# A change to a kernel

A Trainium2 kernel in Tile. Each change is traced through the code before it is run; then its result is given, and at the end why.

## The inputs

The reference program's inputs, by name, type and shape:

~~~text
x: float32 [625, 1024]
src: int32 [20625]
dst: int32 [20625]
edge_type_8: int32 [20625]
L0_gnn_weight: float32 [8, 1024, 1024]
L0_gnn_root: float32 [1024, 1024]
L0_gnn_bias: float32 [1024]
L0_gnn_w_gate: float32 [2048, 1024]
L0_gnn_b_gate: float32 [1024]
L0_ffn_weight_int8: int8 [1024, 1024]
L0_ffn_weight_scale: float32 [1024, 1]
L0_ffn_bias: float32 [1024]
L1_gnn_W: float32 [1024, 1024]
L1_gnn_b: float32 [1024]
L1_ffn_router_w: float32 [1024, 8]
L1_ffn_w1: float32 [8, 1024, 256]
L1_ffn_b1: float32 [8, 256]
L1_ffn_w2: float32 [8, 256, 1024]
L1_ffn_b2: float32 [8, 1024]
L1_ffn_sw1: float32 [1024, 256]
L1_ffn_sb1: float32 [256]
L1_ffn_sw2: float32 [256, 1024]
L1_ffn_sb2: float32 [1024]
~~~

## The kernel

This version passes the check below. Parts that the changes do not touch are left out, as marked.

~~~python
from contextlib import ExitStack
import concourse.bass as bass
import concourse.tile as tile
from concourse import mybir
from concourse.masks import make_identity
from concourse._compat import with_exitstack
F32 = mybir.dt.float32
BF16 = mybir.dt.bfloat16
F32R = mybir.dt.float32r
I32 = mybir.dt.int32
I8 = mybir.dt.int8
AF = mybir.ActivationFunctionType
ALU = mybir.AluOpType
AX = mybir.AxisListType
PSUM = bass.MemoryType.PSUM
DRAM = bass.MemoryType.DRAM
N = 625
D = 1024
P = 125
P16 = 112
NT = N // P
KD = D // 128
HC = 512
R = 8
E = 20625
ET = E // P
LIMIT = 4095
PAIRS = ((0, 1), (2, 3))
EG = 11
BEFORE = 4096.0
YB = 8
NE = 8
NL = 3
F = 256
CAP = 196
CP = CAP // 2
EPS = 1e-5
MAGIC = 12582912.0
NN = N * N
ZC = 509
COLS = 48 * ZC
# ... lines 42 to 73 left out
):
    nc = tc.nc
    const = ctx.enter_context(tc.tile_pool(name="const", bufs=1))
    keep = ctx.enter_context(tc.tile_pool(name="keep", bufs=1))
    small = ctx.enter_context(tc.tile_pool(name="small", bufs=4))
    dram = ctx.enter_context(tc.tile_pool(name="dram", bufs=1, space=DRAM))
    ps_mm = ctx.enter_context(tc.tile_pool(name="ps_mm", bufs=4, space=PSUM))
    ps_tr = ctx.enter_context(tc.tile_pool(name="ps_tr", bufs=2, space=PSUM))
    ps_sm = ctx.enter_context(tc.tile_pool(name="ps_sm", bufs=2, space=PSUM))
    wts = ctx.enter_context(tc.tile_pool(name="wts", bufs=4))
    def after(d, earlier):
        for e in earlier:
            tc.add_manual_dep(
                d.ins,
                e.ins.name,
                mybir.DependencyInfo(mybir.DependencyClass.Sync, mybir.DependencyReason.DATA),
                reason="memory that indices choose",
            )
    def behind(d, earlier):
        tc.add_manual_dep(
            d.ins,
            earlier.ins.name,
            mybir.DependencyInfo(mybir.DependencyClass.NoSync, mybir.DependencyReason.DATA),
            reason="issue order",
        )
    def mm_tile():
        return ps_mm.tile([128, HC], F32, tag="mm", name="mm")
    queued = []
    def in_order(d):
        if queued:
            behind(d, queued[-1])
        queued.append(d)
        return d
    def spread(queue, o, i):
        return [queue.dma_start(o[a:b], i[a:b]) for a, b in ((0, P16), (P16, P))]
    def row_tile(pool, v, tag, queue=nc.sync):
        t = pool.tile([P, v.shape[0]], F32, tag=tag, name=tag)
        spread(queue, t, bass.AP(tensor=v.tensor, offset=v.offset, ap=[[0, P], [1, v.shape[0]]]))
        return t
    def w_chunk(pool, w, k0, c0, nk=4, cols=HC, chain=False):
        t = pool.tile([128, nk, cols], F32, tag="w", name="w")
        d = nc.sync.dma_start(
            t,
            w[k0 * 128 : (k0 + nk) * 128, c0 : c0 + cols].rearrange("(k p) n -> p k n", p=128),
        )
        if pool is wts or chain:
            in_order(d)
        return t
    def rsqrt(y, v, shape):
        s = small.tile(shape, F32, tag="rq_s", name="rq_s")
        nc.scalar.activation(s, v, AF.Sqrt)
        y0 = small.tile(shape, F32, tag="rq_y", name="rq_y")
        nc.vector.reciprocal(y0, s)
        t = small.tile(shape, F32, tag="rq_t", name="rq_t")
        nc.vector.tensor_mul(t, v, y0)
        nc.vector.tensor_mul(t, t, y0)
        nc.vector.tensor_scalar(t, t, -0.5, 1.5, op0=ALU.mult, op1=ALU.add)
        nc.vector.tensor_mul(y, y0, t)
    def ln_stats(mean_rstd, v):
        st = small.tile([P, 2, 6], F32, tag="ln_st", name="ln_st")
        for c in range(2):
            nc.vector.bn_stats(st[:, c, :], v[:, c * HC : (c + 1) * HC])
        mv = small.tile([P, 2], F32, tag="ln_mv", name="ln_mv")
        nc.vector.bn_aggr(mv, st.rearrange("p a b -> p (a b)"))
        nc.vector.tensor_copy(mean_rstd[:, 0:1], mv[:, 0:1])
        ve = small.tile([P, 1], F32, tag="ln_ve", name="ln_ve")
        nc.vector.tensor_scalar_add(ve, mv[:, 1:2], EPS)
        rsqrt(mean_rstd[:, 1:2], ve, [P, 1])
    def ln_apply(o, v, mean_rstd):
        return nc.vector.tensor_scalar(
            o, v, mean_rstd[:, 0:1], mean_rstd[:, 1:2], op0=ALU.subtract, op1=ALU.mult
        )
    def layernorm(o, v):
        mr = small.tile([P, 2], F32, tag="ln_mr", name="ln_mr")
        ln_stats(mr, v)
        return ln_apply(o, v, mr)
    def transposed(oT, c0, v, n, evacuate=None):
        for g in range(KD // 4):
            ps = ps_tr.tile([128, 4, 128], F32, tag="tr", name="tr")
            for k in range(4):
                f = (4 * g + k) * 128
                last = nc.tensor.transpose(ps[:, k, :n], v[:, f : f + 128], ident[:n, :n])
            o = oT[:, 4 * g : 4 * g + 4, c0 : c0 + n]
            if evacuate is None:
                nc.scalar.copy(o, ps[:, :, :n])
            else:
                evacuate(o, ps[:, :, :n])
        return last
    ident = const.tile([128, 128], F32, name="ident")
    make_identity(nc, ident)
    ones = const.tile([P, P], F32, name="ones")
    nc.vector.memset(ones, 1.0)
    ones_r = const.tile([P, 2], F32R, name="ones_r")
    nc.vector.tensor_copy(ones_r, ones[:, :2])
    tri = const.tile([P, P], F32, name="tri")
    nc.gpsimd.affine_select(
        tri, ones, pattern=[[1, P]], compare_op=ALU.is_gt, fill=0.0, base=0, channel_multiplier=-1
    )
    xT = keep.tile([128, KD, N], F32, name="xT")
    X = [keep.tile([P, D], F32, name=f"X{t}") for t in range(NT)]
    mr0 = [keep.tile([P, 2], F32, name=f"mr{t}") for t in range(NT)]
    rc = keep.tile([P, R, NT], F32, name="rc")
    deg = keep.tile([P, NT], F32, name="deg")
    btot_flat = keep.tile([128, NT * N], F32, name="btot")
    btot = btot_flat[:P, :].rearrange("p (k n) -> p k n", k=NT)
    tokens = dram.tile([N + 2 * CP, D], F32, name="tokens")
    total = dram.tile([N + 2 * CP, D], F32, name="total")
    key_rows = dram.tile([ET, P], F32, name="key_rows")
    convs = ctx.enter_context(ExitStack())
    yp = convs.enter_context(tc.tile_pool(name="yp", bufs=YB))
    units = ctx.enter_context(ExitStack())
    tp = units.enter_context(tc.tile_pool(name="tp", bufs=1))
    rows = units.enter_context(tc.tile_pool(name="rows", bufs=1))
    up = units.enter_context(tc.tile_pool(name="up", bufs=2))
    edges = ctx.enter_context(ExitStack())
    ep = edges.enter_context(tc.tile_pool(name="ep", bufs=1))
    ew = edges.enter_context(tc.tile_pool(name="ew", bufs=2))
    pe_last = None
    posted = []
    group = []
    counting = iter(())
    def on_pe(f, *args, **flags):
        nonlocal pe_last
        if pe_last is None:
            pe_last = f(*args, **flags)
        else:
            with tc.issue_after(pe_last.ins):
                pe_last = f(*args, **flags)
    def load_x(t):
        for d in spread(nc.sync, X[t], x[t * P : (t + 1) * P, :]):
            in_order(d)
    def weight_block(w, i, h):
        return w_chunk(wts, w, 4 * i, h * HC)
    load_x(NT - 1)
    root_w = [[weight_block(root, 0, 0), None], [None, None]]
    load_x(0)
    root_w[1][0] = weight_block(root, 1, 0)
    load_x(1)
    for i in range(2):
        root_w[i][1] = weight_block(root, i, 1)
    for t in range(2, NT - 1):
        load_x(t)
    if not exact:
        raw = ep.tile([P, 3, ET], I32, name="raw")
        for i, v in enumerate((src, dst, etype)):
            spread(nc.scalar, raw[:, i, :], v.rearrange("(p t) -> p t", p=P))
        zero = ep.tile([128, ZC], F32, name="zero")
        nc.vector.memset(zero, 0.0)
        table_rows = table.rearrange("(p c z) o -> p c (z o)", p=128, z=ZC)
        group = []
        def clear_table(c):
            group.append(
                in_order(
                    nc.sync.dma_start(
                        table_rows[:, c : c + 12, :], zero[:, None, :].to_broadcast([128, 12, ZC])
                    )
                )
            )
        clear_table(0)
        clear_table(12)
        fl = ep.tile([P, 3, ET], F32, name="fl")
        key = ep.tile([P, ET], F32, name="key")
        keyT = ep.tile([128, 2, P], F32, name="keyT")
        def make_keys():
            nc.vector.tensor_copy(fl, raw)
            nc.vector.scalar_tensor_tensor(
                key, fl[:, 0, :], float(N), fl[:, 1, :], op0=ALU.mult, op1=ALU.add
            )
            nc.vector.scalar_tensor_tensor(
                key, fl[:, 2, :], float(NN), key, op0=ALU.mult, op1=ALU.add
            )
            ps = ps_tr.tile([128, 4, 128], F32, tag="tr", name="tr")
            for i, n in enumerate((128, ET - 128)):
                nc.tensor.transpose(ps[:n, i, :P], key[:, i * 128 : i * 128 + n], ident[:P, :P])
                nc.vector.tensor_copy(keyT[:n, i, :], ps[:n, i, :P])
                for a, b in ((0, n // 16 * 16), (n // 16 * 16, n)):
                    if a < b:
                        nc.scalar.dma_start(key_rows[i * 128 + a : i * 128 + b, :], keyT[a:b, i, :])
        spare = ep.tile([P, EG], F32, name="spare")
        nc.gpsimd.iota(
            spare,
            pattern=[[P, EG]],
# ... lines 256 to 260 left out
        WM = (2 * EG - 1) * P
        wm = ep.tile([P, WM], F32, name="wm")
        nc.gpsimd.memset(wm, 1.0)
        nc.gpsimd.affine_select(
            wm,
            wm,
# ... lines 267 to 272 left out
        hits = ep.tile([P, ET], F32, name="hits")
        idx = ep.tile([P, ET], I32, name="idx")
        def count_edges():
            nonlocal group
            group_ = group
            last_sent = []
            for g in range(ET // EG):
                kr = ew.tile([P, EG * P], F32, tag="kr", name="kr")
                rows_g = key_rows[g * EG : (g + 1) * EG, :]
                d = nc.gpsimd.dma_start(
                    kr, bass.AP(tensor=rows_g.tensor, offset=rows_g.offset, ap=[[0, P], [1, EG * P]])
                )
                if g >= 3:
                    behind(d, last_sent[g - 3])
                for j in range(EG):
                    c = g * EG + j
                    junk = ep.tile([P, EG * P], F32, tag="junk", name="junk")
                    d = nc.vector.scalar_tensor_tensor(
                        junk,
                        kr,
                        key[:, c : c + 1],
                        wm[:, (EG - 1 - j) * P : (2 * EG - 1 - j) * P],
                        op0=ALU.is_equal,
                        op1=ALU.mult,
                        accum_out=hits[:, c : c + 1],
                    )
                    if posted:
                        behind(d, posted[-1])
                    yield
                s = slice(g * EG, (g + 1) * EG)
                first = ew.tile([P, EG], F32, tag="first", name="first")
                nc.vector.tensor_scalar(first, hits[:, s], BEFORE - 0.5, None, op0=ALU.is_lt)
                dd = ew.tile([P, EG], F32, tag="dd", name="dd")
                nc.vector.tensor_sub(dd, key[:, s], spare)
                nc.vector.tensor_mul(dd, dd, first)
                nc.vector.tensor_add(idx[:, s], dd, spare)
                sent = []
                for j in range(EG):
                    c = g * EG + j
                    d = nc.gpsimd.indirect_dma_start(
                        out=table,
                        out_offset=bass.IndirectOffsetOnAxis(ap=idx[:, c : c + 1], axis=0),
                        in_=hits[:, c : c + 1],
                        in_offset=None,
                        compute_op=ALU.add,
                    )
                    for other in sent:
                        tc.declare_no_dep(d.ins, other.ins, reason="keys of a group differ")
                    after(d, group_)
                    sent.append(d)
                group_ = sent
                last_sent.append(sent[-1])
            group = group_
    rel_b_row = row_tile(rows, rel_b, "row", nc.scalar)
    b_gate_row = row_tile(rows, b_gate, "row2", nc.scalar)
    sums = btot_flat[:, : 3 * len(PAIRS) * 4 * P].rearrange("p (s k n) -> p s k n", k=4, n=P)
    def block(t, i):
        return xT[:, 4 * i : 4 * i + 4, t * P : (t + 1) * P]
    def post(d):
        posted.append(d)
    def combine_rows(p):
        t0, t1 = PAIRS[p]
        s1, s2, s4 = (sums[:, 3 * p + i] for i in range(3))
        nc.vector.tensor_add(s1, block(t1, 0), block(t1, 1))
        nc.vector.tensor_sub(s2, s1, block(t0, 0))
        nc.vector.tensor_sub(block(t1, 0), block(t0, 0), block(t1, 0))
        post(nc.vector.tensor_sub(s4, block(t0, 1), s2))
    def combine_weights(b):
        t1, t2, t4 = (tp.tile([128, 4, HC], F32, tag=f"t{i}", name=f"t{i}") for i in (1, 2, 4))
        for o, v, w in ((t1, b[0][1], b[0][0]), (t2, b[1][1], t1), (t4, b[1][0], t2)):
            d = nc.vector.tensor_sub(o, v, w)
            if posted:
                behind(d, posted[-1])
        return t1, t2, t4
    def quarter(ps, lhs, rhs, start=True, stop=True):
        for k in range(4):
            last = nc.tensor.matmul(
                ps[:P, :], lhs[:, k], rhs[:, k], start=(start and k == 0), stop=(stop and k == 3)
            )
        return last
    paced = 0
    def go_on():
        nonlocal paced
        paced += 1
        for _ in range(2 if paced % 6 == 0 else 1):
            next(counting, None)
    def tile_alone(b, put, h):
        ps = mm_tile()
        for i in range(2):
            on_pe(quarter, ps, block(NT - 1, i), b[i][h], i == 0, i == 1)
            go_on()
        nc.scalar.copy(put(NT - 1, h), ps[:P, :])
    def tile_pair(b, ts, put, p, between=()):
        t0, t1 = PAIRS[p]
        s1, s2, s4 = (sums[:, 3 * p + i] for i in range(3))
        steps = iter(between)
        def product(lhs, rhs):
            ps = mm_tile()
            on_pe(quarter, ps, lhs, rhs)
            for f in next(steps, ()):
                f()
            go_on()
            return ps[:P, :]
        p1, u2, u3 = (up.tile([P, HC], F32, tag=f"u{i}", name=f"u{i}") for i in range(3))
        ps = product(block(t0, 0), b[0][0])
        nc.scalar.copy(p1, ps)
        ps = product(s2, ts[1])
        post(nc.vector.tensor_add(u2, ps, p1))
        ps = product(block(t0, 1), b[1][0])
        post(nc.vector.tensor_add(put(t0, 0), ps, p1))
        ps = product(block(t1, 0), b[0][1])
        post(nc.vector.tensor_add(u3, ps, u2))
        ps = product(s1, ts[0])
        post(nc.vector.tensor_add(put(t1, 1), ps, u3))
        post(nc.vector.tensor_add(u2, ps, u2))
        ps = product(block(t1, 1), ts[2])
        post(nc.vector.tensor_add(put(t1, 0), ps, u3))
        ps = product(s4, b[1][1])
        post(nc.vector.tensor_add(put(t0, 1), ps, u2))
    def last_weight(b):
        nc.vector.tensor_sub(b[0][1], b[1][1], b[0][1])
    def normed_tile(t):
        ln_stats(mr0[t], X[t])
        ln_apply(X[t], X[t], mr0[t])
    def turned_tile(t):
        on_pe(transposed, xT, t * P, X[t], P)
    def put_root(t, h):
        return X[t][:, h * HC : (h + 1) * HC]
    normed_tile(NT - 1)
    turned_tile(NT - 1)
    normed_tile(0)
    if not exact:
        make_keys()
    normed_tile(1)
    tile_alone(root_w, put_root, 0)
    turned_tile(0)
    turned_tile(1)
    combine_rows(0)
    root_t = combine_weights(root_w)
    tile_alone(root_w, put_root, 1)
    last_weight(root_w)
    for t in range(2, NT - 1):
        normed_tile(t)
    tile_pair(
        root_w, root_t, put_root, 0,
        [(), (), (), (), (lambda: turned_tile(2),), (lambda: turned_tile(3), lambda: combine_rows(1))],
    )
    tile_pair(root_w, root_t, put_root, 1)
    for t in range(NT):
        nc.vector.tensor_add(X[t], X[t], rel_b_row)
    ydram = [dram.tile([P, NT, D], F32, name=f"yd{r}") for r in range(R)]
    held = {}
    GATE_X = R
    def unit(r):
        nonlocal counting
        w = rel_w[r] if r < R else w_gate[D:]
        b = [[None, None], [None, None]]
        for h in range(2):
            for i in range(2):
                b[i][h] = weight_block(w, i, h)
                if r == 0 and not exact and i == 1:
                    clear_table(24 + 12 * h)
        if r == 0 and not exact:
            counting = count_edges()
        ys = {}
        def put(t, h):
            if t not in ys:
                ys[t] = yp.tile([P, D], F32, tag="y", name="y")
            return ys[t][:, h * HC : (h + 1) * HC]
        def send(ts):
            for t in ts:
                if r == GATE_X:
                    nc.vector.tensor_add(ys[t], ys[t], b_gate_row)
                if r < R - 1:
                    spread(nc.scalar, ydram[r][:, t, :], ys[t])
                elif r == GATE_X:
                    spread(nc.scalar, gate_x[:, t, :], ys[t])
        ts = combine_weights(b)
        for h in range(2):
            tile_alone(b, put, h)
        last_weight(b)
        send((NT - 1,))
        for p in range(len(PAIRS)):
            tile_pair(b, ts, put, p)
            send(PAIRS[p])
        held[r] = ys
    gate_x = dram.tile([P, NT, D], F32, name="gate_x")
    for r in (*range(R - 1), GATE_X, R - 1):
        unit(r)
    for _ in counting:
        pass
    act_last = nc.scalar.copy(rc[:, 0, :], ident[:P, :NT])
    edges.close()
    units.close()
    counts = table[: R * NN, :].rearrange("(r s d) o -> r s (d o)", r=R, s=N)
    bp = convs.enter_context(tc.tile_pool(name="bp", bufs=2))
    crp = convs.enter_context(tc.tile_pool(name="crp", bufs=1))
    hp = convs.enter_context(tc.tile_pool(name="hp", bufs=7))
    def apply_counts(r, h, a, y, pool):
        hs = slice(h * HC, (h + 1) * HC)
        if h == 0:
            one = (ones_r if a.dtype == F32R else ones)[:, :2]
            crow = pool.tile([1, N], F32, tag="crow", name="crow")
            for c0, c1 in ((0, 376), (375, N)):
                cn = ps_sm.tile([128, HC], F32, tag="sm", name="cn")
                for k in range(NT):
                    nc.tensor.matmul(
                        cn[:2, : c1 - c0], one, a[:, k, c0:c1], start=(k == 0), stop=(k == NT - 1)
                    )
                nc.vector.tensor_scalar_max(crow[:, c0:c1], cn[:1, : c1 - c0], 1.0)
        for t in range(NT):
            ps = mm_tile()
            for k in range(NT):
                lhs = a[:, k, t * P : (t + 1) * P]
                for part in y[k]:
                    last = nc.tensor.matmul(
                        ps[:P, :],
                        lhs,
                        part,
                        start=(k == 0 and part is y[k][0]),
                        stop=(k == NT - 1 and part is y[k][-1]),
                    )
            if h == 0 and t == 0:
                ct = ps_tr.tile([128, 4, 128], F32, tag="tr", name="tr")
                for j in range(NT):
                    nc.tensor.matmul(
                        ct[:P, 0, j : j + 1], crow[:, j * P : (j + 1) * P], ones[:1, :1]
                    )
                nc.vector.reciprocal(rc[:, r, :], ct[:P, 0, :NT])
            added = nc.vector.scalar_tensor_tensor(
                X[t][:, hs],
                ps[:P, :],
                rc[:, r, t : t + 1],
                X[t][:, hs],
                op0=ALU.mult,
                op1=ALU.add,
            )
        return last, added
    counted = {}
    def count_tiles(r):
        return counts[r].rearrange("(k p) d -> p k d", p=P)
    for r in range(R):
        for a, b in ((0, P16), (P16, P)):
            d = nc.gpsimd.dma_start(
                btot[a:b], count_tiles(r)[a:b], **({"accum_op": ALU.add} if r else {})
            )
            after(d, group)
    def load_counts(r):
        counted[r] = bp.tile([P, NT, N], F32 if exact else F32R, tag="b", name="b")
        for d in spread(nc.sync, counted[r].bitcast(F32), count_tiles(r)):
            after(in_order(d), group)
    def load_y(r, ks):
        for k in ks:
            y = yp.tile([P, D], F32, tag="y", name="y")
            for d in spread(nc.sync, y, ydram[r][:, k, :]):
                in_order(d)
            held.setdefault(r, {})[k] = y
    def use_counts(r):
        for h in range(2):
            halves = []
            for k in range(NT):
                y = held[r][k][:, h * HC : (h + 1) * HC]
                if exact:
                    halves.append([y])
                    continue
                hi = hp.tile([P, HC], F32R, tag="hi", name="hi")
                behind(nc.scalar.copy(hi, y), act_last)
                lo = hp.tile([P, HC], F32R, tag="lo", name="lo")
                nc.vector.tensor_sub(lo, y, hi.bitcast(F32))
                halves.append([lo, hi])
            with tc.issue_after(pe_last.ins):
                last, added = apply_counts(r, h, counted[r], halves, crp)
        return last, added
    order = [R - 1, *range(R - 1)]
    load_counts(order[0])
    load_counts(order[1])
    gate_w = [[weight_block(w_gate, i, h) for i in range(2)] for h in range(2)]
    for n, r in enumerate(order):
        if n + 1 < R:
            load_y(order[n + 1], range(YB - NT))
        pe_last, added = use_counts(r)
        if n + 1 < R:
            load_y(order[n + 1], range(YB - NT, NT))
        if n + 2 < R:
            load_counts(order[n + 2])
    convs.close()
    late = ctx.enter_context(tc.tile_pool(name="late", bufs=4))
    work = ctx.enter_context(tc.tile_pool(name="work", bufs=2))
    mp = ctx.enter_context(tc.tile_pool(name="mp", bufs=1))
    tail = ctx.enter_context(ExitStack())
    cp = tail.enter_context(tc.tile_pool(name="cp", bufs=1))
    gated = tail.enter_context(ExitStack())
    gp = gated.enter_context(tc.tile_pool(name="gp", bufs=1))
    def flat_tile(dt=F32):
        return gp.tile([128, NT * D], dt, tag="flat", name="flat")
    flat = flat_tile()
    uT = flat[:, : KD * N].rearrange("p (k n) -> p k n", k=KD)
    th, gx = [], []
    for t in range(NT):
        transposed(uT, t * P, X[t], P)
        th_flat = gp.tile([128, D], F32, name=f"th{t}")
        th.append(th_flat[:P, :])
        nc.scalar.activation(th[t], X[t], AF.Tanh)
        for d in spread(nc.sync, X[t], x[t * P : (t + 1) * P, :]):
            in_order(d)
    for t in range(NT):
        xn = work.tile([P, D], F32, tag="xn", name="xn")
        ln_apply(xn, X[t], mr0[t])
        nc.vector.tensor_sub(th[t], th[t], xn)
        nc.gpsimd.tensor_add(X[t], X[t], xn)
    def gate(t, h):
        hs = slice(h * HC, (h + 1) * HC)
        ps = mm_tile()
        for i in range(2):
            for k in range(4):
                last = nc.tensor.matmul(
                    ps[:P, :],
                    uT[:, 4 * i + k, t * P : (t + 1) * P],
                    gate_w[h][i][:, k, :],
                    start=(i == 0 and k == 0),
                    stop=(i == 1 and k == 3),
                )
        z = work.tile([P, HC], F32, tag="z", name="z")
        nc.vector.tensor_add(z, ps[:P, :], gx[t][:, hs])
        nc.vector.tensor_mul(z, z, th[t][:, hs])
        added = nc.vector.tensor_add(X[t][:, hs], z, X[t][:, hs])
        return last, added
    def raw_chunk():
        return late.tile([128, 4, HC], F32, tag="w", name="w").rearrange("p a b -> p (a b)")
# ... lines 602 to 609 left out
    for k in range(KD):
        nc.gpsimd.tensor_copy(wb[k // 4][:, k % 4, :], w8[:, k, :])
    q_bias_row = row_tile(work, q_bias, "row")
    am = gp.tile([P, NT], F32, name="am")
    dis = cp.tile([P, NT], F32, name="dis")
    for t in range(NT):
        gx_t = work.tile([P, D], F32, tag="gx", name="gx")
        for d in spread(nc.sync, gx_t, gate_x[:, t, :]):
            in_order(d)
        gx.append(gx_t)
        for h in range(2):
            with tc.issue_after(pe_last.ins):
                pe_last, added = gate(t, h)
        if t == 1:
            behind(nc.vector.tensor_reduce(deg, btot, AX.X, ALU.add), added)
            dm = small.tile([P, 1], F32, tag="dm", name="dm")
            nc.vector.tensor_reduce(dm, deg, AX.X, ALU.max)
            deg1 = cp.tile([P, NT], F32, name="deg1")
            nc.vector.tensor_scalar_add(deg1, deg, 1.0)
            rsqrt(dis, deg1, [P, NT])
            for k in range(NT):
                nc.vector.tensor_add(
                    btot[:, k, k * P : (k + 1) * P], btot[:, k, k * P : (k + 1) * P], ident[:P, :P]
                )
        if t == 3 and not exact:
            ps = ps_sm.tile([128, HC], F32, tag="sm", name="dmT")
            with tc.issue_after(pe_last.ins):
                pe_last = nc.tensor.transpose(ps[:P, :P], dm.to_broadcast([P, P]), ident[:P, :P])
            nc.vector.tensor_reduce(dmi, ps[:P, :P], AX.X, ALU.max)
        xq = th[t]
        layernorm(xq, X[t])
        nc.vector.tensor_reduce(am[:, t : t + 1], xq, AX.X, ALU.max, apply_absolute_value=True)
        if t < NT - 1:
            transposed(xT, t * P, xq, P)
            nc.gpsimd.tensor_add(X[t], X[t], q_bias_row)
    aT = cp.tile([P, NT * N], F32 if exact else F32R, tag="aT", name="aT")
    aT = aT.rearrange("p (k n) -> p k n", k=NT)
    with tc.issue_after(pe_last.ins):
        for k in range(NT):
            for j0, j1 in ((0, 4), (4, NT)):
                ps = ps_tr.tile([128, 4, 128], F32, tag="tr", name="tr")
                for j in range(j0, j1):
                    nc.tensor.transpose(
                        ps[:P, j - j0, :P], btot[:, k, j * P : (j + 1) * P], ident[:P, :P]
                    )
                nc.scalar.copy(aT[:, j0:j1, k * P : (k + 1) * P], ps[:P, : j1 - j0, :P])
        transposed(xT, (NT - 1) * P, th[NT - 1], P)
    am1 = small.tile([P, 1], F32, tag="am1", name="am1")
    nc.vector.tensor_reduce(am1, am, AX.X, ALU.max)
    ps = ps_sm.tile([128, HC], F32, tag="sm", name="amT")
    pe_last = nc.tensor.transpose(ps[:, :P], am1.to_broadcast([P, 128]), ident[:P, :P])
    xs_scale = small.tile([128, 1], F32, tag="xs_scale", name="xs_scale")
    nc.vector.tensor_reduce(xs_scale, ps[:, :P], AX.X, ALU.max)
    nc.vector.tensor_scalar(xs_scale, xs_scale, 1.0 / 127.0, EPS, op0=ALU.mult, op1=ALU.max)
    inv = small.tile([128, 1], F32, tag="inv", name="inv")
    nc.vector.reciprocal(inv, xs_scale)
    q_flat = btot_flat.bitcast(BF16)[:, : KD * N]
    qT = q_flat.rearrange("p (k n) -> p k n", k=KD)
    dve_last = []
    def in_turn(d):
        if dve_last:
            behind(d, dve_last[-1])
        dve_last.append(d)
    def quantize(t):
        v = xT[:, :, t * P : (t + 1) * P]
        in_turn(nc.vector.tensor_scalar(v, v, inv, MAGIC, op0=ALU.mult, op1=ALU.add))
        q = qT[:, :, t * P : (t + 1) * P]
        nc.vector.tensor_scalar(q, v, MAGIC - 128.0, MAGIC, op0=ALU.max, op1=ALU.subtract)
        in_turn(nc.vector.tensor_scalar_min(q, q, 127.0))
        if t == NT - 1:
            in_turn(nc.vector.tensor_add(X[t], X[t], q_bias_row))
    q_scale_row = row_tile(work, q_scale, "row")
    gcn_b_row = row_tile(work, gcn_b, "row")
# ... lines 683 to 685 left out
    if not exact:
        los = [late.tile([128, 2 * D], F32R, tag="w", name="w") for _ in range((NT + 1) // 2)]
        for t in range(NT):
            parts[t].append(los[t // 2][:P, t % 2 * D : (t % 2 + 1) * D])
    def quantized(t):
        for h in range(2):
# ... lines 692 to 701 left out
            z = work.tile([P, HC], F32, tag="z", name="z")
# ... lines 703 to 710 left out
    def columns(t):
        transposed(xT, t * P, th[t], P)
        for h in range(2):
# ... lines 714 to 723 left out
            z = work.tile([P, HC], F32, tag="z", name="z")
# ... lines 725 to 739 left out
    def rows_of(t, h, ps, ks):
        for k in ks:
            for part in parts[k]:
                last = nc.tensor.matmul(
                    ps[:P, :],
                    aT[:, k, t * P : (t + 1) * P],
                    part[:, h * HC : (h + 1) * HC],
                    start=(k == 0 and part is parts[k][0]),
                    stop=(k == NT - 1 and part is parts[k][-1]),
                )
        return last
    rw = mp.tile([128, KD, NE], F32, name="rw")
    nc.scalar.dma_start(rw, router_w.rearrange("(k p) e -> p k e", p=128))
    b1_sb = mp.tile([128, NE, 2], F32, name="b1_sb")
    nc.scalar.dma_start(b1_sb, b1)
    sb1_sb = mp.tile([128, 2], F32, name="sb1_sb")
    nc.scalar.dma_start(sb1_sb, sb1)
    zrow = work.tile([P, D], F32, tag="xn", name="xn")[:CP, :]
# ... lines 758 to 762 left out
    def iota(t, pattern, base, channel):
        nc.gpsimd.iota(
            t,
            pattern=pattern,
            base=base,
            channel_multiplier=channel,
            allow_small_or_imprecise_dtypes=True,
        )
        return t
    io8 = iota(mp.tile([P, NT, NE], F32, name="io8"), [[0, NT], [1, NE]], -NE, 0)
    io_cap = iota(mp.tile([P, CAP], F32, name="io_cap"), [[1, CAP]], 0, 0)
    io_tok = iota(mp.tile([P, NT, NE], F32, name="io_tok"), [[P, NT], [0, NE]], 0, 1)
    io_free = iota(mp.tile([CP, 2, NE], F32, name="io_free"), [[CP, 2], [0, NE]], N, 1)
    digits = mp.tile([P, NT, 2], BF16, name="digits")
    iota(digits[:, :, 0], [[1, NT]], 0, 0)
    iota(digits[:, :, 1], [[0, NT]], 0, 1)
    ones_b = mp.tile([P, P], BF16, name="ones_b")
    nc.gpsimd.tensor_copy(ones_b, ones)
    tri_b = mp.tile([P, P], BF16, name="tri_b")
    nc.gpsimd.tensor_copy(tri_b, tri)
    lgT = mp.tile([NE, N], F32, name="lgT")
    ps_lg = ps_sm.tile([128, HC], F32, tag="sm", name="lg")
# ... lines 785 to 806 left out
    def router(t):
        transposed(xT, t * P, th[t], P)
        ts = slice(t * P, (t + 1) * P)
        ps = ps_sm.tile([128, HC], F32, tag="sm", name="lgT")
        for k in range(KD):
            last = nc.tensor.matmul(
                ps[:NE, :P], rw[:, k, :], xT[:, k, ts], start=(k == 0), stop=(k == KD - 1)
            )
        nc.scalar.copy(lgT[:, ts], ps[:NE, :P])
        return last
    hidden = []
    def shared_hidden(fc):
        f, c0, c1 = fc
# ... lines 820 to 834 left out
    def logits(_):
        for t in range(NT):
            last = nc.tensor.transpose(
                ps_lg[:P, t * NE : (t + 1) * NE], lgT[:, t * P : (t + 1) * P], ident[:NE, :NE]
            )
        return last
    def in_steps(steps):
        nonlocal pe_last
        for step, arg in steps:
            with tc.issue_after(pe_last.ins):
                pe_last = step(arg)
# ... lines 846 to 853 left out
    def tile3(name, dt=F32):
        return mp.tile(S3, dt, name=name)
    def tile2(name):
        return mp.tile([P, NT], F32, name=name)
    def wide(v):
        return v[:, :, None].to_broadcast(S3)
# ... lines 860 to 870 left out
    NM = 2 * NE + NL
    both = mp.tile([P, NT, NM], BF16, name="masks")
# ... lines 873 to 875 left out
    def argmax_mask(i, v):
        top = tile2(f"top{i}")
        nc.vector.tensor_reduce(top, v, AX.X, ALU.max)
        eq = tile3(f"eq{i}")
        nc.vector.tensor_tensor(eq, v, wide(top), ALU.is_equal)
        nc.vector.tensor_mul(eq, eq, io8)
        nc.vector.tensor_reduce(best[i], eq, AX.X, ALU.min)
        nc.vector.tensor_tensor(masks[:, :, i, :], io8, wide(best[i]), ALU.is_equal)
# ... lines 884 to 890 left out
    pos_tile = ps_sm.tile([128, HC], F32, tag="sm", name="pos")
    pos_ps = pos_tile[:P, : (NT + 1) * NM].rearrange("p (t c) -> p t c", t=NT + 1)
    def positions(_):
        for t in range(NT + 1):
            for j in range(t):
                last = nc.tensor.matmul(
                    pos_ps[:, t, :], ones_b, both[:, j, :], start=(j == 0), stop=(t == NT and j == t - 1)
                )
            if t < NT:
                nc.tensor.matmul(pos_ps[:, t, :], tri_b, both[:, t, :], start=(t == 0), stop=True)
        return last
    in_steps(((positions, None), (shared_hidden, (0, 3 * P, N)), (shared_hidden, (1, 3 * P, N))))
    pos_all = mp.tile([P, NT + 1, NM], F32, name="posn")
    nc.vector.tensor_copy(pos_all, pos_ps)
    pos = pos_all[:, :, : 2 * NE].rearrange("p t (i e) -> p t i e", i=2)
    taken = mp.tile([P, 1, NE], F32, name="taken")
# ... lines 907 to 910 left out
    brings = mp.tile([P, 2, NT, NE, 3], F32, name="brings")
# ... lines 912 to 935 left out
    slots = mp.tile([CP, 2, NE, 3], F32, name="slots")
    token_i = mp.tile([CP, 2, NE], I32, name="token_i")
    free = mp.tile([CP, 2, NE], F32, name="free")
    numbered = []
    def fill_slots(j):
        ps = ps_sm.tile([128, HC], F32, tag="sm", name="slots")
# ... lines 942 to 955 left out
    aT_flat = cp.tile([P, NT * N], F32, tag="aT", name="aT")
    spots = aT_flat[:, : NL * NT * CAP // 2].bitcast(BF16)
    spots = spots.rearrange("p (e t c) -> p e t c", e=NL, t=NT)
    before = mp.tile([P, NT, NL], F32, name="before")
    out_i = mp.tile([CP, 2, NL], I32, name="out_i")
    def find_others():
        nc.vector.tensor_scalar(before, others, -float(N), float(N), op0=ALU.mult, op1=ALU.add)
        nc.vector.tensor_add(before, before, pos_all[:, :NT, 2 * NE :])
        for e in range(NL):
            for t in range(NT):
                d = nc.vector.tensor_scalar(
                    spots[:, e, t, :], io_cap, before[:, t, e : e + 1], None, op0=ALU.is_equal
                )
                behind(d, numbered[-1])
    def fill_others(_):
        ps = ps_sm.tile([128, HC], F32, tag="sm", name="others")
# ... lines 972 to 982 left out
        rest_of = mp.tile([CP, 2, NL], F32, name="rest_of")
        taken_of = slots[:, :, NE - NL :, 0]
        nc.vector.tensor_scalar(rest_of, ps[:, :, :, 0], float(P), None, op0=ALU.mult)
        nc.vector.tensor_add(rest_of, rest_of, ps[:, :, :, 1])
        nc.vector.tensor_scalar(out_i, taken_of, -1.0, 1.0, op0=ALU.mult, op1=ALU.add)
        nc.vector.tensor_mul(rest_of, rest_of, out_i)
        nc.vector.tensor_add(out_i, rest_of, slots[:, :, NE - NL :, 1])
        return last
    sb2_row = row_tile(work, sb2, "row")
    base = []
    def shared_out(t):
        for h in range(2):
            hs = slice(h * HC, (h + 1) * HC)
            ps = mm_tile()
            for f in range(2):
                last = nc.tensor.matmul(
                    ps[:P, :],
                    hT[:, f, t * P : (t + 1) * P],
# ... lines 1001 to 1004 left out
            z = work.tile([P, HC], F32, tag="z", name="z")
            nc.vector.tensor_add(z, ps[:P, :], sb2_row[:, hs])
            nc.vector.scalar_tensor_tensor(
                X[t][:, hs], z, 0.1, X[t][:, hs], op0=ALU.mult, op1=ALU.add
            )
        base.extend(spread(nc.sync, total[t * P : (t + 1) * P, :], X[t]))
# ... lines 1011 to 1014 left out
    tiles = {
        "xeT": [flat[:, c : c + KD * CAP].rearrange("p (k c) -> p k c", k=KD) for c in (2 * N, 2 * N + KD * CAP)],
        "ye": [v[:CP, : 2 * D].rearrange("p (j d) -> p j d", j=2) for v in (aT_flat, btot_flat)],
        "b2": [v[:CP, 2 * D : 3 * D] for v in (aT_flat, btot_flat)],
        "he": [th_flat[:, c : c + 2 * CAP].rearrange("p (f c) -> p f c", f=2) for c in (0, HC)],
    }
    def rows_at(j, e, direct=False):
        at = out_i[:, j, e - NE + NL :][:, :1] if direct else token_i[:, j, e : e + 1]
        return bass.IndirectOffsetOnAxis(ap=at, axis=0)
    def flat_rows(v):
        return v[:N, :].rearrange("n d -> (n d)").rearrange("(a b) -> a b", a=80)
    weights = {}
    def load_weights(e):
        weights[e] = (
            w_chunk(wts, w1[e], 0, 0, nk=KD, cols=F),
            w_chunk(late, w2[e], 0, 0, nk=2, cols=D, chain=True),
        )
    def load_bias(e):
        in_order(
            nc.sync.dma_start(
                tiles["b2"][e % 2],
                bass.AP(tensor=b2.tensor, offset=b2.offset + e * D, ap=[[0, CP], [1, D]]),
            )
        )
    def gather(e):
        for j in range(2):
            nc.gpsimd.indirect_dma_start(
                out=rows_of_slots(e, j), out_offset=None, in_=tokens, in_offset=rows_at(j, e)
            )
    def rows_of_slots(e, j):
        return th[2 * (e % 2) + j][:CP, :]
    def turn(e):
        for j in range(2):
            last = transposed(tiles["xeT"][e % 2], j * CP, rows_of_slots(e, j), CP)
        return last
# ... lines 1050 to 1061 left out
                tiles["he"][e % 2][:, f, :], ps[:, :CAP], AF.Silu, bias=b1_sb[:, e, f : f + 1]
# ... lines 1063 to 1066 left out
    def expert_out(e):
        nonlocal sent
        ye, b2_row, he = (tiles[v][e % 2] for v in ("ye", "b2", "he"))
        earlier, sent = sent, []
        for j in range(2):
            gate_of = slots[:, j, e, 2:3]
            b2g = work.tile([P, D], F32, tag="xn", name="xn")[:CP, :]
# ... lines 1074 to 1125 left out
def gnn_ffn_kernel(ctx: ExitStack, tc: tile.TileContext, *args: bass.AP):
    nc = tc.nc
    shared = ctx.enter_context(tc.tile_pool(name="shared", bufs=1))
    dram = ctx.enter_context(tc.tile_pool(name="shared_dram", bufs=1, space=DRAM))
    table = dram.tile([128 * COLS, 1], F32, name="table")
    dmi = shared.tile([P, 1], I32, name="dmi")
    sent = layers(tc, False, table, dmi, *args)
    most = nc.values_load(dmi[0:1, 0:1], min_val=0, max_val=E)
    with tc.If(most > LIMIT):
        layers(tc, True, table, dmi, *args, sent=sent)
_INS = [
# ... lines 1137 to 1141 left out
_LAYOUT = {
# ... lines 1143 to 1148 left out
_OUTS = [((N, D), "float32")]
def kernel(**inputs):
# ... lines 1151 to 1157 left out
    for name in _INS:
# ... lines 1159 to 1161 left out
        args.append(nc.dram_tensor(f"in_{name}_dram", a.shape, _mybir.dt.from_np(a.dtype), kind="ExternalInput").ap())
    for i, (shape, dtype) in enumerate(_OUTS):
        dt = _mybir.dt.from_np(_np.dtype(dtype))
        args.append(nc.dram_tensor(f"out_{i}_dram", shape, dt, kind="ExternalOutput").ap())
# ... lines 1166 to 1171 left out
~~~

## The check

Each version is built for the chip and then run in the instruction-level simulator with its race detector on. The run must end, and the outputs must be finite and agree with the reference within bounds. A version can fail by a data race, a semaphore race, a deadlock, NaN or inf, wrong values, a read of memory that it has not written, or a refusal by the build. The simulator fills memory that was never written with NaN and refuses most reads of bytes that still belong to an earlier tile. Tile gives a tile its slot at its first write; tiles of one tag take their slots in the order in which the code first writes them, while other ready work may be reordered; a deadlock over slots is found when the kernel is built. The race detector takes semaphore waits and drains, with what follows from them, as order. Queue order serves between TensorE's matmuls and transposes, except in the row-tile case below; on another engine it does not order a compute instruction's write after an earlier compute instruction's read, whatever the distance. It also counts as data races, when nothing orders them, two engines on one PSUM bank and 32-partition quadrant, reads included; two matmuls from different row tiles of one tiling mode into one bank and quadrant; and two Pool instructions in which different Q7 cores both read or both write the same 16 partitions, the cores being counted from each operand's start partition. A wait on an engine's compute instruction covers its earlier compute instructions. Most reads of SBUF or PSUM bytes last written under another tensor's name are refused, padding included.

## Change 1, to the kernel above

~~~diff
--- before.py
+++ after.py
@@ -131,14 +131,14 @@
         nc.vector.tensor_mul(y, y0, t)
     def ln_stats(mean_rstd, v):
         st = small.tile([P, 2, 6], F32, tag="ln_st", name="ln_st")
-        for c in range(2):
-            nc.vector.bn_stats(st[:, c, :], v[:, c * HC : (c + 1) * HC])
+        first, _ = [nc.vector.bn_stats(st[:, c, :], v[:, c * HC : (c + 1) * HC]) for c in range(2)]
         mv = small.tile([P, 2], F32, tag="ln_mv", name="ln_mv")
         nc.vector.bn_aggr(mv, st.rearrange("p a b -> p (a b)"))
         nc.vector.tensor_copy(mean_rstd[:, 0:1], mv[:, 0:1])
         ve = small.tile([P, 1], F32, tag="ln_ve", name="ln_ve")
         nc.vector.tensor_scalar_add(ve, mv[:, 1:2], EPS)
         rsqrt(mean_rstd[:, 1:2], ve, [P, 1])
+        return first
     def ln_apply(o, v, mean_rstd):
         return nc.vector.tensor_scalar(
             o, v, mean_rstd[:, 0:1], mean_rstd[:, 1:2], op0=ALU.subtract, op1=ALU.mult
@@ -173,6 +173,7 @@
     X = [keep.tile([P, D], F32, name=f"X{t}") for t in range(NT)]
     mr0 = [keep.tile([P, 2], F32, name=f"mr{t}") for t in range(NT)]
     rc = keep.tile([P, R, NT], F32, name="rc")
+    reached = keep.tile([P, R, NT], F32, name="reached")
     deg = keep.tile([P, NT], F32, name="deg")
     btot_flat = keep.tile([128, NT * N], F32, name="btot")
     btot = btot_flat[:P, :].rearrange("p (k n) -> p k n", k=NT)
@@ -235,7 +236,7 @@
         key = ep.tile([P, ET], F32, name="key")
         keyT = ep.tile([128, 2, P], F32, name="keyT")
         def make_keys():
-            nc.vector.tensor_copy(fl, raw)
+            behind(nc.vector.tensor_copy(fl, raw), normed[-1])
             nc.vector.scalar_tensor_tensor(
                 key, fl[:, 0, :], float(N), fl[:, 1, :], op0=ALU.mult, op1=ALU.add
             )
@@ -323,8 +324,6 @@
                 group_ = sent
                 last_sent.append(sent[-1])
             group = group_
-    rel_b_row = row_tile(rows, rel_b, "row", nc.scalar)
-    b_gate_row = row_tile(rows, b_gate, "row2", nc.scalar)
     sums = btot_flat[:, : 3 * len(PAIRS) * 4 * P].rearrange("p (s k n) -> p s k n", k=4, n=P)
     def block(t, i):
         return xT[:, 4 * i : 4 * i + 4, t * P : (t + 1) * P]
@@ -354,7 +353,7 @@
     def go_on():
         nonlocal paced
         paced += 1
-        for _ in range(2 if paced % 6 == 0 else 1):
+        for _ in range(2 if paced % 4 == 0 else 1):
             next(counting, None)
     def tile_alone(b, put, h):
         ps = mm_tile()
@@ -391,18 +390,21 @@
         post(nc.vector.tensor_add(put(t0, 1), ps, u2))
     def last_weight(b):
         nc.vector.tensor_sub(b[0][1], b[1][1], b[0][1])
+    normed = []
     def normed_tile(t):
-        ln_stats(mr0[t], X[t])
-        ln_apply(X[t], X[t], mr0[t])
+        d = ln_stats(mr0[t], X[t])
+        if normed:
+            behind(d, normed[-1])
+        normed.append(ln_apply(X[t], X[t], mr0[t]))
     def turned_tile(t):
         on_pe(transposed, xT, t * P, X[t], P)
     def put_root(t, h):
         return X[t][:, h * HC : (h + 1) * HC]
     normed_tile(NT - 1)
     turned_tile(NT - 1)
-    normed_tile(0)
     if not exact:
         make_keys()
+    normed_tile(0)
     normed_tile(1)
     tile_alone(root_w, put_root, 0)
     turned_tile(0)
@@ -410,6 +412,9 @@
     combine_rows(0)
     root_t = combine_weights(root_w)
     tile_alone(root_w, put_root, 1)
+    with tc.issue_after(pe_last.ins):
+        rel_b_row = row_tile(rows, rel_b, "row", nc.scalar)
+        b_gate_row = row_tile(rows, b_gate, "row2", nc.scalar)
     last_weight(root_w)
     for t in range(2, NT - 1):
         normed_tile(t)
@@ -417,6 +422,8 @@
         root_w, root_t, put_root, 0,
         [(), (), (), (), (lambda: turned_tile(2),), (lambda: turned_tile(3), lambda: combine_rows(1))],
     )
+    if not exact:
+        counting = count_edges()
     tile_pair(root_w, root_t, put_root, 1)
     for t in range(NT):
         nc.vector.tensor_add(X[t], X[t], rel_b_row)
@@ -424,7 +431,6 @@
     held = {}
     GATE_X = R
     def unit(r):
-        nonlocal counting
         w = rel_w[r] if r < R else w_gate[D:]
         b = [[None, None], [None, None]]
         for h in range(2):
@@ -432,8 +438,6 @@
                 b[i][h] = weight_block(w, i, h)
                 if r == 0 and not exact and i == 1:
                     clear_table(24 + 12 * h)
-        if r == 0 and not exact:
-            counting = count_edges()
         ys = {}
         def put(t, h):
             if t not in ys:
@@ -466,20 +470,10 @@
     units.close()
     counts = table[: R * NN, :].rearrange("(r s d) o -> r s (d o)", r=R, s=N)
     bp = convs.enter_context(tc.tile_pool(name="bp", bufs=2))
-    crp = convs.enter_context(tc.tile_pool(name="crp", bufs=1))
+    crp = convs.enter_context(tc.tile_pool(name="crp", bufs=2))
     hp = convs.enter_context(tc.tile_pool(name="hp", bufs=7))
-    def apply_counts(r, h, a, y, pool):
+    def apply_counts(r, h, a, y, beside):
         hs = slice(h * HC, (h + 1) * HC)
-        if h == 0:
-            one = (ones_r if a.dtype == F32R else ones)[:, :2]
-            crow = pool.tile([1, N], F32, tag="crow", name="crow")
-            for c0, c1 in ((0, 376), (375, N)):
-                cn = ps_sm.tile([128, HC], F32, tag="sm", name="cn")
-                for k in range(NT):
-                    nc.tensor.matmul(
-                        cn[:2, : c1 - c0], one, a[:, k, c0:c1], start=(k == 0), stop=(k == NT - 1)
-                    )
-                nc.vector.tensor_scalar_max(crow[:, c0:c1], cn[:1, : c1 - c0], 1.0)
         for t in range(NT):
             ps = mm_tile()
             for k in range(NT):
@@ -493,12 +487,16 @@
                         stop=(k == NT - 1 and part is y[k][-1]),
                     )
             if h == 0 and t == 0:
-                ct = ps_tr.tile([128, 4, 128], F32, tag="tr", name="tr")
+                ct = ps_tr.tile([128, 4, 128], F32, tag="tr", name="tr")[:P, 0, : 2 * NT]
                 for j in range(NT):
                     nc.tensor.matmul(
-                        ct[:P, 0, j : j + 1], crow[:, j * P : (j + 1) * P], ones[:1, :1]
+                        ct[:, 2 * j : 2 * j + 2],
+                        over[r][:, j * P : (j + 1) * P],
+                        (ones if exact else ones_r)[:, :2],
                     )
-                nc.vector.reciprocal(rc[:, r, :], ct[:P, 0, :NT])
+                ct = ct.rearrange("p (t v) -> p t v", v=2)[:, :, 0]
+                nc.vector.tensor_scalar_max(reached[:, r, :], ct, 1.0)
+                nc.vector.reciprocal(rc[:, r, :], reached[:, r, :])
             added = nc.vector.scalar_tensor_tensor(
                 X[t][:, hs],
                 ps[:P, :],
@@ -507,27 +505,36 @@
                 op0=ALU.mult,
                 op1=ALU.add,
             )
+            if (h, t) in beside:
+                beside[h, t]()
         return last, added
     counted = {}
     def count_tiles(r):
         return counts[r].rearrange("(k p) d -> p k d", p=P)
-    for r in range(R):
-        for a, b in ((0, P16), (P16, P)):
-            d = nc.gpsimd.dma_start(
-                btot[a:b], count_tiles(r)[a:b], **({"accum_op": ALU.add} if r else {})
-            )
-            after(d, group)
     def load_counts(r):
         counted[r] = bp.tile([P, NT, N], F32 if exact else F32R, tag="b", name="b")
         for d in spread(nc.sync, counted[r].bitcast(F32), count_tiles(r)):
             after(in_order(d), group)
+    over = {}
+    def over_sources(r):
+        over[r] = crp.tile([P, N], F32 if exact else F32R, tag="over", name="over")
+        with nc.allow_low_precision(reason="exact as long as the branch at the end isn't taken"):
+            nc.vector.tensor_reduce(
+                over[r], counted[r].bitcast(F32).rearrange("p k n -> p n k"), AX.X, ALU.add
+            )
+    def over_relations(r):
+        v = counted[r].bitcast(F32)
+        if r == order[0]:
+            nc.gpsimd.tensor_copy(btot, v)
+        else:
+            nc.vector.tensor_add(btot, btot, v)
     def load_y(r, ks):
         for k in ks:
             y = yp.tile([P, D], F32, tag="y", name="y")
             for d in spread(nc.sync, y, ydram[r][:, k, :]):
                 in_order(d)
             held.setdefault(r, {})[k] = y
-    def use_counts(r):
+    def use_counts(r, beside):
         for h in range(2):
             halves = []
             for k in range(NT):
@@ -541,16 +548,21 @@
                 nc.vector.tensor_sub(lo, y, hi.bitcast(F32))
                 halves.append([lo, hi])
             with tc.issue_after(pe_last.ins):
-                last, added = apply_counts(r, h, counted[r], halves, crp)
+                last, added = apply_counts(r, h, counted[r], halves, beside)
         return last, added
     order = [R - 1, *range(R - 1)]
     load_counts(order[0])
     load_counts(order[1])
-    gate_w = [[weight_block(w_gate, i, h) for i in range(2)] for h in range(2)]
+    over_sources(order[0])
     for n, r in enumerate(order):
+        if n == R - 3:
+            gate_w = [[weight_block(w_gate, i, h) for i in range(2)] for h in range(2)]
+        beside = {(0, 2): lambda r=r: over_relations(r)}
+        if n + 1 < R:
+            beside[1, 1] = lambda r=order[n + 1]: over_sources(r)
         if n + 1 < R:
             load_y(order[n + 1], range(YB - NT))
-        pe_last, added = use_counts(r)
+        pe_last, added = use_counts(r, beside)
         if n + 1 < R:
             load_y(order[n + 1], range(YB - NT, NT))
         if n + 2 < R:
@@ -567,12 +579,15 @@
         return gp.tile([128, NT * D], dt, tag="flat", name="flat")
     flat = flat_tile()
     uT = flat[:, : KD * N].rearrange("p (k n) -> p k n", k=KD)
-    th, gx = [], []
+    th, gx, tanhs = [], [], []
+    def turn_u(t):
+        def evacuate(o, v):
+            behind(tanhs[t], nc.scalar.copy(o, v))
+        on_pe(transposed, uT, t * P, X[t], P, evacuate=evacuate)
     for t in range(NT):
-        transposed(uT, t * P, X[t], P)
         th_flat = gp.tile([128, D], F32, name=f"th{t}")
         th.append(th_flat[:P, :])
-        nc.scalar.activation(th[t], X[t], AF.Tanh)
+        tanhs.append(nc.scalar.activation(th[t], X[t], AF.Tanh))
         for d in spread(nc.sync, X[t], x[t * P : (t + 1) * P, :]):
             in_order(d)
     for t in range(NT):
@@ -612,6 +627,8 @@
     q_bias_row = row_tile(work, q_bias, "row")
     am = gp.tile([P, NT], F32, name="am")
     dis = cp.tile([P, NT], F32, name="dis")
+    turn_u(0)
+    turn_u(1)
     for t in range(NT):
         gx_t = work.tile([P, D], F32, tag="gx", name="gx")
         for d in spread(nc.sync, gx_t, gate_x[:, t, :]):
@@ -620,10 +637,17 @@
         for h in range(2):
             with tc.issue_after(pe_last.ins):
                 pe_last, added = gate(t, h)
+            if h == 0 and t >= 2:
+                on_pe(transposed, xT, (t - 2) * P, th[t - 2], P)
+        if t + 2 < NT:
+            turn_u(t + 2)
         if t == 1:
             behind(nc.vector.tensor_reduce(deg, btot, AX.X, ALU.add), added)
             dm = small.tile([P, 1], F32, tag="dm", name="dm")
             nc.vector.tensor_reduce(dm, deg, AX.X, ALU.max)
+            dm2 = small.tile([P, 1], F32, tag="dm2", name="dm2")
+            nc.vector.tensor_reduce(dm2, reached.rearrange("p r t -> p (r t)"), AX.X, ALU.max)
+            nc.vector.tensor_max(dm, dm, dm2)
             deg1 = cp.tile([P, NT], F32, name="deg1")
             nc.vector.tensor_scalar_add(deg1, deg, 1.0)
             rsqrt(dis, deg1, [P, NT])
@@ -640,8 +664,8 @@
         layernorm(xq, X[t])
         nc.vector.tensor_reduce(am[:, t : t + 1], xq, AX.X, ALU.max, apply_absolute_value=True)
         if t < NT - 1:
-            transposed(xT, t * P, xq, P)
             nc.gpsimd.tensor_add(X[t], X[t], q_bias_row)
+    on_pe(transposed, xT, (NT - 2) * P, th[NT - 2], P)
     aT = cp.tile([P, NT * N], F32 if exact else F32R, tag="aT", name="aT")
     aT = aT.rearrange("p (k n) -> p k n", k=NT)
     with tc.issue_after(pe_last.ins):
~~~

### Trace

1. The diff, hunk by hunk.
   - `ln_stats` returns its first `bn_stats`.
   - New `reached` [P, 8, 5] F32 in `keep`.
   - `make_keys`: the `fl` copy goes behind `normed[-1]`.
   - `rel_b_row` and `b_gate_row` loads move after the second root `tile_alone`.
   - `go_on` takes an extra step every 4 calls, formerly 6.
   - `normed_tile` chains on DVE; `make_keys()` moves before `normed_tile(0)`.
   - `counting = count_edges()` moves from unit 0 to before root pair 1.
   - `crp` gets 2 slots; `crow` and its `cn` matmuls go; `ct` becomes [P, 10], fed by `over[r]`.
   - The accumulating DMAs into `btot` go; `over_sources` and `over_relations` replace them; `gate_w` loads move to n == 5.
   - Tanh loop: `transposed(uT, ...)` leaves it; `turn_u` is added and called at the gate loop.
   - Gate loop: transposes of `th` into `xT` come later; `dm2` joins `dm`.

2. `normed` and `make_keys`. `normed = []` is bound before the first `normed_tile(NT - 1)`, which appends one entry, so `normed[-1]` exists when `make_keys()` runs. Each edge points to an instruction already traced on DVE: stats of tile 0 behind apply of tile 4, and so on. No loop arises from these.

3. Row loads. `tc.issue_after(pe_last.ins)` adds edges only to instructions on the engine of `pe_last`, TensorE; the loads are on `nc.scalar`, so nothing is constrained. `rel_b_row` is first read in `nc.vector.tensor_add(X[t], X[t], rel_b_row)`, later in the trace, and `b_gate_row` in `send`. Both are bound by then.

4. Early counting. Does a scatter get traced before the second half of the table clears is in its `after` list? `paced` stands at 2 + 2 + 7 = 11 when `counting` is set. Root pair 1 makes 7 calls, `paced` 12 to 18, with double steps at 12 and 16: 9 `next` calls, which run j = 0 to 8. The scatters of g = 0 come at the twelfth `next`. Unit 0 calls `clear_table(24)` and `clear_table(36)` before its first `go_on`. `group_ = group` is the same list object, so the appends show in it. Call 19 makes step 10, call 20 makes 11 and 12, with four clears listed. The suspicion closes on `group_ = group`.

5. Does counting finish? It needs 165 yields plus a last step. From root pair 1 on there are 7 + 9 × 18 = 169 calls with an extra step on every fourth; that is over 200, and `for _ in counting` drains any rest. `group = group_` is set before `load_counts`.

6. `over_sources`. `over[r]` [125, 625] is written by a DVE `tensor_reduce` of `counted[r].bitcast(F32)` viewed as p n k, within `nc.allow_low_precision`. TensorE takes `over[r][:, j * P : (j + 1) * P]`, 125 columns, and `ones_r[:, :2]`, both F32R (F32 and `ones` in the exact pass). Output is [125, 2] at columns 2j, 2j+1 of one PSUM bank. Each group is a single matmul, so clearing the bits of the bank loses no data, as the Trainium skill's PSUM page says that only bits are cleared. `ct[:, :, 0]` picks even columns, all written.

7. Slots of `over` and `counted`. For n = 0, `over[7]` is written before the loop; at (1, 1) `over[0]` is written, `counted[0]` being loaded already. At n = 1 `over[1]` takes the slot of `over[7]`, whose matmuls ran at h = 0 of n = 0. At n = 7 no next one is asked for. `load_counts(order[n + 2])` comes after `over_relations(order[n])` at (0, 2). No cycle.

8. `btot`. At n = 0 a GpSimd copy of all [125, 5, 625] writes it, SBUF to SBUF; n = 1 to 7 add on DVE. All 8 relations enter. Tile tracks the overlap with `sums` in the same tile, `btot_flat`. `reached` is written for all r before `dm2` reads it.

9. `gate_w` at n == 5. The 4 `wts` slots were last read by the last unit's products, finished independently of these loads; the Sync chain therefore advances. `gate_w` is bound before `gate`. Growth of SBUF is about 2.5 KB in the conv phase (`crow` 2500 B once against `over` 2500 B twice), where bp, crp, hp, yp and wts leave wide room; elsewhere a few hundred bytes, small.

10. `turn_u`, the main move. Before the change, `transposed(uT, t * P, X[t], P)` was traced before the reload of `X[t]`. Now the order of trace for t = 0 is:
    - `tanhs.append(nc.scalar.activation(th[t], X[t], AF.Tanh))`, which reads `X[0]`;
    - `spread(nc.sync, X[t], x[t * P : (t + 1) * P, :])`, which overwrites `X[0]`;
    - `ln_apply(xn, X[t], mr0[t])`, then `nc.gpsimd.tensor_add(X[t], X[t], xn)`, which writes `X[0]`;
    - `turn_u(0)`, whose transposes read `X[0]`.
    
    Is `X[t]` still the convolution result at `turn_u`? In trace order it is x + xn. `X` is a list of `keep` tiles with one slot each and no printed line rebinds it. Lines 602 to 609 are left out; the diff does not alter them. The transposes therefore depend by RAW on the GpSimd add.

11. The edge in `evacuate`: `behind(tanhs[t], nc.scalar.copy(o, v))`. By the signature `behind(d, earlier)`, the Tanh is `d` and the copy is `earlier`: the Tanh must be issued after the copy. Follow t = 0:
    - the Tanh waits to be issued after the ScalarE copy of `ps` into `uT`;
    - the copy waits for the four transposes into `ps` (RAW);
    - the transposes wait for the GpSimd add on `X[0]` (RAW);
    - the add waits for the reload DMA of `X[0]` (RAW);
    - the DMA waits for the Tanh's read of `X[0]` (WAR).
    
    This is a closed cycle of five instructions. Can any link be void? The reload covers all 125 rows in two parts, 0 to 112 and 112 to 125, and the Tanh reads all of them. The manual edge is recorded between two ScalarE instructions, and scheduling runs only on leaving the context, so a forward edge takes effect. Both copies (g = 0 and 1) carry it, and tiles 1 to 4 repeat it through `turn_u(1)` and `turn_u(t + 2)`.

12. Correction of scope: were the edge ignored, the cycle would go but `uT` would hold x + xn in place of the conv result, and the gate products would be wrong. So no reading of this hunk yields the reference.

13. The `th` transposes into `xT`: columns t − 2 = 0, 1, 2 are done at t = 2, 3, 4, column 3 after the loop and column 4 in the `aT` block. All five are written before `quantize`. `th[t - 2]` is the normalised tile by then. This closes.

14. Weighing. Hunks other than `turn_u` trace cleanly. The cycle of step 11 is certain on every schedule, since each link is a recorded dependency, and it is met when the build schedules. Wrong values of step 12 would come only later, and a refusal of some new operand has no printed support. The expected failure is that scheduling cannot place the first Tanh, the reload and the transposes: a deadlock found at the build.

Verdict before the run: it deadlocks (chance of passing: 3 in 100).

### Result

The version deadlocked.

~~~text
DeadlockException: Deadlock detected!
Tile row_4751 (needed by I-4752, InstDMACopy from kernel.py::108) is waiting for a slot of tag 'row' (without tag= or offset=, a tile's tag is its name) of pool 'work' (bufs=2); all of that tag's slots are held by row_4294, row_4748.
If the tiles on a line above must be live at the same time, raise bufs= for their tag or give some of them another tag.
  line 1190, in kernel: with _tile.TileContext(nc) as tc:
~~~

## Trying a fix

Step 11 found this fault. The printed slot stall is its consequence: row_4751, likely `gcn_b_row`, needs a `row` slot held by row_4294 and row_4748, likely `q_bias_row` and `q_scale_row`. `q_bias_row` waits behind blocked gates. Transposes and copies must precede Tanh and reload.

~~~diff
--- before.py
+++ after.py
@@ -582,11 +582,16 @@
     th, gx, tanhs = [], [], []
     def turn_u(t):
+        copies = []
         def evacuate(o, v):
-            behind(tanhs[t], nc.scalar.copy(o, v))
+            copies.append(nc.scalar.copy(o, v))
         on_pe(transposed, uT, t * P, X[t], P, evacuate=evacuate)
+        return copies
     for t in range(NT):
+        copies = turn_u(t)
         th_flat = gp.tile([128, D], F32, name=f"th{t}")
         th.append(th_flat[:P, :])
         tanhs.append(nc.scalar.activation(th[t], X[t], AF.Tanh))
+        for d in copies:
+            behind(tanhs[t], d)
         for d in spread(nc.sync, X[t], x[t * P : (t + 1) * P, :]):
             in_order(d)
@@ -628,6 +633,4 @@
     am = gp.tile([P, NT], F32, name="am")
     dis = cp.tile([P, NT], F32, name="dis")
-    turn_u(0)
-    turn_u(1)
     for t in range(NT):
         gx_t = work.tile([P, D], F32, tag="gx", name="gx")
@@ -640,6 +643,4 @@
             if h == 0 and t >= 2:
                 on_pe(transposed, xT, (t - 2) * P, th[t - 2], P)
-        if t + 2 < NT:
-            turn_u(t + 2)
         if t == 1:
             behind(nc.vector.tensor_reduce(deg, btot, AX.X, ALU.add), added)
~~~

Every transpose now reads the convolution result before the reload, and each Tanh follows copies already traced, so the cycle disappears and `uT` holds the right values. No tile or slot is added. The gate transposes lose their late placement, but the copy-before-Tanh order remains. The main risk is a second fault hidden by the deadlock, in the new count reductions, the F32R operands of `ct` or the earlier counting. Chance of passing: 81 in 100.

The patched version passed the check.

The pass shows that the deadlock is gone and the outputs agree with the reference; the version was not run on a chip. The patch cures the fault, giving up the placement of the `uT` transposes among the gates. Delaying the Tanh, the reload and the uses of the reloaded `X[t]` until the late transposes could keep it. The other hunks passed together; none was tested alone.

## Why change 1 failed

The deciding rule comes from the code: `behind(d, earlier)` orders `d` after `earlier`, while dependencies through a tile follow trace order. An edge to a later-traced copy is safe only if nothing that copy needs waits for `d`. Before the change the transposes stood ahead of both the Tanh and the reload, with no manual edge between copy and Tanh, so they read the convolution result and no wait led back.

On a chip. The build stops while the instructions are being ordered, so no program exists and nothing reaches a chip.

The trace in hindsight. The forecast of a deadlock was right, and step 11 decided it by following the data dependencies back from the copy to the Tanh. The result bears out its assumption that a forward manual edge takes effect.

Step 12's second fault, transposes reading x + xn, is absent from the patched version, which traces them before the reload. Dropping the edge alone would have left it.

To carry over. When a manual issue-order edge makes an earlier-traced instruction wait for a later-traced one, follow the data dependencies from the later back to the earlier, above all when a buffer both depend on is overwritten in between. A slot message may name a tile far downstream of the cycle.
